# A change to a kernel

A Trainium2 kernel in raw Bass. Each change is traced through the code before it is run; then its result is given, and at the end why.

## The inputs

The reference program's inputs, by name, type and shape:

~~~text
L0_attn_hidden_states: float32 [16, 256, 128]
L0_attn_Wq: float32 [128, 128]
L0_attn_bq: float32 [128]
L0_attn_Wk: float32 [128, 128]
L0_attn_bk: float32 [128]
L0_attn_Wv: float32 [128, 128]
L0_attn_bv: float32 [128]
L0_ffn_w_q: float32 [2048, 128]
L0_ffn_keys: float32 [8, 32, 2, 128]
L0_ffn_expert_down: float32 [1024, 128]
L0_ffn_expert_up: float32 [1024, 128]
L0_ffn_norm_w: float32 [128]
L1_attn_wq: float32 [128, 128]
L1_attn_wk: float32 [128, 128]
L1_attn_wv: float32 [128, 128]
L1_attn_wo: float32 [128, 128]
L1_ffn_gate_w: float32 [128, 8]
L1_ffn_w1: float32 [8, 128, 512]
L1_ffn_b1: float32 [8, 512]
L1_ffn_w2: float32 [8, 512, 128]
L1_ffn_b2: float32 [8, 128]
~~~

## The kernel

This version passes the check below. Parts that the changes do not touch are left out, as marked.

~~~python
from contextlib import ExitStack
import concourse.bass as bass
from concourse import mybir
F32 = mybir.dt.float32
BF16 = mybir.dt.bfloat16
I32 = mybir.dt.int32
U32 = mybir.dt.uint32
ALU = mybir.AluOpType
ACT = mybir.ActivationFunctionType
AX_X = mybir.AxisListType.X
P = 128
D = 128
B, S = 16, 256
TB = S // P
NT = B * TB
LAND = 64
PH, NKEYS, TOPK = 8, 32, 8
NEXP = NKEYS * NKEYS
EC = NEXP // P
NH, HD = 16, 8
NE, FF = 8, 512
# ... lines 22 to 24 left out
HB = 64
QPART = (0, 1, 2, 0, 0, 1)
# ... lines 27 to 32 stand in the diff
C_IOTA8, C_IOTAST = 1152, 1160
# ... lines 34 to 58 left out
class Marks:
    def __init__(self, eng, sem, base):
        self.eng, self.sem, self.base, self.n = eng, sem, base, 0
    def did(self, ins):
        ins.then_inc(self.sem, 1)
        self.n += 1
        return self.n
    def need(self, n):
        self.eng.wait_ge(self.sem, self.base + n)
def bc(ap, axis, n):
    ap = ap.unsqueeze(axis)
    return ap.broadcast_to([n if k == axis else s for k, s in enumerate(ap.shape)])
def build(nc, x, Wq, bq, Wk, bk, Wv, bv, w_q, keys, e_down, e_up, norm_w, wq1, wk1, wv1, wo1,
          gate_w, w1, b1, w2, b2, consts, out):
    with ExitStack() as ctx:
        def sb(name, shape, dt=F32):
            return ctx.enter_context(nc.sbuf_tensor(name, shape, dt))
        def sem(name):
            return ctx.enter_context(nc.semaphore(name))
        bank = [ctx.enter_context(nc.psum_tensor(f"bank{k}", [P, 512], F32)) for k in range(8)]
        cst = sb("cst", [P, C_STAY])
        ident = cst[:, C_IDENT:C_IDENT + P]
# ... lines 81 to 87 left out
        bqkv0 = sb("bqkv0", [P, 3 * D])
        keysT = sb("keysT", [P, 512])
        fold = sb("fold", [P, 512])
        downT = sb("downT", [P, NEXP])
        up = sb("up", [P, EC, D])
        nw = sb("nw", [P, 1])
        wqkvg1 = sb("wqkvg1", [P, 3 * D + NE])
        wo_sb = sb("wo_sb", [P, D])
        w1_sb = sb("w1_sb", [P, NE * FF])
        w2_sb = sb("w2_sb", [P, NE * FC * D])
        b1_rows = sb("b1_rows", [NE * FC, P])
# ... lines 99 to 105 stand in the diff
        mv = sb("mv", [P, TB, 2])
# ... lines 107 to 110 left out
        xrT = sb("xrT", [P, 512])
# ... lines 112 to 115 left out
        zrec = sb("zrec", [P, TB, 2])
# ... lines 117 to 120 left out
        eqT = sb("eqT", [P, TB * P])
# ... lines 122 to 135 stand in the diff
        hid = sb("hid", [P, 4, 512])
        hc = sb("hc", [P, 2, 512])
        xn1 = sb("xn1", [P, TB, D])
        xn1T = sb("xn1T", [P, TB * P])
        ra = sb("ra", [P, 2 * NH * HD])
# ... lines 141 to 146 stand in the diff
        lgf = sb("lgf", [P, TB])
# ... lines 148 to 150 left out
        split = sb("split", [P, TB, 2, NH, HB], BF16)
# ... lines 152 to 161 left out
        o_sb = sb("o_sb", [P, TB, D])
        oT = sb("oT", [P, TB * P])
# ... lines 164 to 172 left out
        tile_e = sb("tile_e", [P, ST])
# ... lines 174 to 179 stand in the diff
        yg = sb("yg", [P, 4, D])
        fin = pair[:, 0].rearrange("p (a b) c -> p a (b c)", a=4)
# ... lines 182 to 197 stand in the diff
            "f_h", "f_y_ps", "f_y", "final")}
# ... lines 199 to 203 left out
        def since(e, which, i, per, n):
            if isinstance(i, int) and i * per + n - per <= 0:
                return
# ... lines 207 to 213 stand in the diff
            sp.dma_start(cst[:], consts[:, 0:C_STAY]).then_inc(s.loaded_consts, 16)
            sp.dma_start(sel_rows, consts[:, C_SEL:C_ALL]).then_inc(s.loaded_consts, 16)
            xv = x.rearrange("b (t p) d -> p (b t) d", p=P)
            xs_ = xall[:].rearrange("p (n d) -> p n d", d=D)
            for q in range(4):
                sp.dma_start(xs_[:, q * 8:(q + 1) * 8, :], xv[:, q * 8:(q + 1) * 8, :]).then_inc(s.loaded_x, 16)
            for k, (w, b) in enumerate(((Wq, bq), (Wk, bk), (Wv, bv))):
                sp.dma_start(wqkv0[:, k * D:(k + 1) * D], w).then_inc(s.loaded_setup, 16)
                sp.dma_start(bqkv0[:, k * D:(k + 1) * D], b.rearrange("(o d) -> o d", o=1).broadcast_to([P, D])).then_inc(s.loaded_setup, 16)
            for k, w in enumerate((wq1, wk1, wv1)):
# ... lines 224 to 229 stand in the diff
            def store(r, k):
                sp.wait_ge(s.f_y, r * RING + (k + 1))
                sp.dma_start(ysorted[bass.ds(r * (RING * P) + k * P, P), :], ys[:, k, :]).then_inc(tile_stored[k], 16)
# ... lines 233 to 240 left out
        def _(pool):
# ... lines 242 to 252 left out
            done = 0
            while done < ST * D:
# ... lines 255 to 262 stand in the diff
                    pool.wait_ge(s.l0_mask, i * UNITS + (u + 1))
                    k = t * (PH - 1) + h
# ... lines 265 to 278 stand in the diff
                if n >= 4:
                    pool.wait_ge(s.final, n - 3)
                pool.indirect_dma_start(yg[:, n % 4, :], None, ysorted,
                                        bass.IndirectOffsetOnAxis(ap=dest_u[:, n:n + 1], axis=0)).then_inc(gathered[n % 4], 16)
        @block.tensor
        def _(pe):
            mm = pe.matmul
# ... lines 286 to 299 left out
            ins.then_inc(s.pe_setup, 1)
# ... lines 301 to 319 stand in the diff
                return ap[HB * (h % 2):HB * (h % 2) + SLOTS * HD, h // 2, :]
            def l1_score(j, h):
                if h == 0:
                    pe.wait_ge(s.l1_T, j * 4 + 4)
                if h >= RING:
                    pe.wait_ge(s.l1_max, j * NH + (h - RING + 1))
                b, q, k = bank[4 + h % RING], head(QT, h), head(KT, h)
                mm(b[:, 128:384], ident_b[:], mask_q[:], start=True, stop=False, skip_group_check=True)
                mm(b[:, 0:256], q[:, P:2 * P], k, start=False, stop=False, skip_group_check=True)
                mm(b[:, 256:384], q[:, 0:P], k[:, 0:P], start=False, stop=True,
                   skip_group_check=True).then_inc(s.l1_s_ps, 1)
            def l1_turn_max(j):
                pe.wait_ge(s.l1_nm, j + 1)
                b = bank[7][:].bitcast(BF16)
                for t in range(TB):
                    ins = pe.transpose(b[:, t * P:(t + 1) * P], nmp[:, t].rearrange("p c r -> p (c r)"), ident_b[:])
                ins.then_inc(s.l1_nmT_ps, 1)
# ... lines 337 to 343 stand in the diff
                diag = b[:, 0:512].rearrange("p (a c) -> p a c", a=2)[:, :, 0:P]
                mm(diag, ident_b[:], mask_k[:], start=True, stop=False, skip_group_check=True)
# ... lines 346 to 349 left out
                mm(b[:, 0:256], sel, nmT[half, :], start=False, stop=False, skip_group_check=True)
# ... lines 351 to 356 stand in the diff
                mm(o[:, 0, h, :], p[:, 0:P], vaug[:, 0, h, :], start=(h == 0), stop=False, skip_group_check=True)
# ... lines 358 to 389 stand in the diff
                    mm(bank[1][:, D:2 * D], kk_sb[:, t, :], kv_sb[:, t, :], start=(t == 0), stop=(t == 1))
# ... lines 391 to 465 stand in the diff
            pe.wait_ge(s.r_te, 1)
# ... lines 467 to 505 left out
        def _(act):
            def copy(o, i_):
                return act.activation(o, i_, ACT.Copy)
            act.wait_ge(s.pe_setup, 1)
            copy(keysT[:], bank[0][:]).then_inc(s.act_setup, 1)
            act.wait_ge(s.pe_setup, 2)
            for c in range(2):
                act.activation(downT[:, c * 512:(c + 1) * 512], bank[1 + c][:], ACT.Copy, scale=nw[:, 0:1]).then_inc(s.act_setup, 1)
            act.wait_ge(s.pe_setup, 3)
# ... lines 515 to 549 stand in the diff
                    act.activation(lge[:, t, :], lg[:, t, :], ACT.Exp, bias=lgneg[:, t:t + 1],
                                   accum_out=lgs[:, t:t + 1]).then_inc(s.l1_lgsum, 1)
                act.wait_ge(s.l1_qkv, j * 2 + 2)
                sp_all = split[:].rearrange("p t w h c -> p (t w h) c")
                r_all = rot[:].rearrange("p t w (h d) -> p (t w h) d", d=HD)
                copy(sp_all[:, :, 0:HD], r_all).then_inc(s.l1_part, 1)
# ... lines 556 to 566 left out
                copy(sp_all[:, :, HD:2 * HD], rest[:]).then_inc(s.l1_part, 1)
                extra(rest, 0, 1)
                extra(rest, 1, 1).then_inc(s.l1_split, 1)
            def l1_turn(j):
                for n, (t, w) in enumerate(((0, 0), (0, 1), (1, 0), (1, 1))):
# ... lines 572 to 609 stand in the diff
                    n = r * RING + k
                    e = act.value_load(tile_ei[0:1, bass.ds(n, 1)], min_val=0, max_val=NE - 1)
# ... lines 612 to 627 left out
        def _(v):
            tt, ts, stt, cp = v.tensor_tensor, v.tensor_scalar, v.scalar_tensor_tensor, v.tensor_copy
# ... lines 630 to 665 left out
            def l0_front(i, c):
                norm_stats(c, i, 2)
                for w in range(2):
                    for t in range(TB):
# ... lines 670 to 722 stand in the diff
                else:
                    dst = m[:, u % RING, :]
                    last = [w for w in range(u) if w % PH and w % RING == u % RING]
                    if last:
                        w = last[-1]
                        v.wait_ge(s.l0_coef, i * (UNITS - TB) + ((w // PH) * (PH - 1) + w % PH))
# ... lines 729 to 735 stand in the diff
                        v.wait_ge(s.l0_up_ps, i * 4 + (k - 1))
                    tt(hc[:, k % 2, :], bank[1 + k % 2][:], hid[:, k, :], ALU.mult).then_inc(s.l0_hc, 1)
# ... lines 738 to 747 stand in the diff
                ins.then_inc(s.l0_xn1, 1)
            def l1_front(j, c):
                cosv = cst[:, C_COS:C_COS + S].rearrange("p (t c) -> p t c", t=TB)
# ... lines 751 to 761 stand in the diff
                    c.did(tt(r2[:, :, 0], ea[:, :, 0], eb[:, :, 1], ALU.subtract))
                    ins = tt(r2[:, :, 1], ea[:, :, 1], eb[:, :, 0], ALU.add)
                    ins.then_inc(s.l1_qkv, 1)
                    apart(v)
                    v.wait_ge(s.l1_qkv, j * 2 + (t + 1))
# ... lines 767 to 772 left out
                ts(lgneg[:], lg8[:, :, 0], -1.0, None, ALU.mult).then_inc(s.l1_lgneg, 1)
                v.wait_ge(s.l1_lgneg, j + 1)
                c.need(c.did(cp(lgf[:], lgi[:, :, 0])))
# ... lines 776 to 781 stand in the diff
                tt(rest[:], r_all, sp_all[:, :, 0:HD], ALU.subtract).then_inc(s.l1_rest, 1)
                v.wait_ge(s.l1_part, j * 2 + 2)
# ... lines 784 to 791 left out
            def l1_max(j, h):
                v.wait_ge(s.l1_s_ps, j * NH + (h + 1))
                b = bank[4 + h % RING]
                v.reduce_max(smax[:, 1, h:h + 1], b[:, 0:256], axis=AX_X)
                v.reduce_max(smax[:, 0, h:h + 1], b[:, 256:384], axis=AX_X).then_inc(s.l1_max, 1)
            def l1_nm(j, c):
                v.wait_ge(s.l1_max, j * NH + NH)
                c.need(c.did(ts(nm[:, :, :, 0], smax[:], -1.0, None, ALU.mult)))
                c.need(c.did(stt(srest[:], smax[:], -1.0, nm[:, :, :, 0], ALU.mult, ALU.subtract)))
                c.need(c.did(cp(nm[:, :, :, 1], srest[:])))
                c.need(c.did(tt(nm[:, :, :, 2], srest[:], nm[:, :, :, 1], ALU.subtract)))
                cp(nmp[:, :, 1, :], nmp[:, :, 0, :]).then_inc(s.l1_nm, 1)
            def l1_norm(j, c):
                v.wait_ge(s.l1_pv, j * NH + NH)
                o = bank[7][:, 0:TB * NH * (HD + 1)].rearrange("p (t h d) -> p t h d", t=TB, h=NH)
                c.need(c.did(v.reciprocal(orec[:], o[:, :, :, HD])))
                for t in range(TB):
# ... lines 809 to 851 stand in the diff
            c.need(c.did(cp(tot[:], bank[1][:, 0:NT * NE])))
# ... lines 853 to 920 left out
~~~

## The check

Each version is built for the chip and then run in the instruction-level simulator with its race detector on. The run must end, and the outputs must be finite and agree with the reference within bounds. A version can fail by a data race, a semaphore race, a deadlock, NaN or inf, wrong values, a read of memory that it has not written, or a refusal by the build. The simulator fills memory that was never written with NaN and refuses most reads of bytes that still belong to an earlier tile.

## Change 1, to the kernel above

~~~diff
--- before.py
+++ after.py
@@ -27,6 +27,7 @@
 KPART = (0, 1, 0, 2, 1, 0)
 UNITS = TB * PH
 RING = 3
+POOL_SUMS = tuple(u for u in range(UNITS) if u % 4)
 ZC = 256
 C_IDENT, C_POOL, C_MASKQ, C_MASKK, C_TRI = 0, 128, 256, 384, 512
 C_COS, C_SIN = 640, 896
@@ -99,7 +100,6 @@
         b1_sb = sb("b1_sb", [P, NE * FC])
         b2_sb = sb("b2_sb", [P, NE * D])
         xall = sb("xall", [P, NT * D])
-        xn1all = sb("xn1all", [P, NT * D])
         onehot = sb("onehot", [P, NT * NE])
         esum = sb("esum", [P, NT])
         st = sb("st", [P, TB, 6])
@@ -122,14 +122,15 @@
         gS = sb("gS", [P, D])
         mS = sb("mS", [P, D])
         sims = sb("sims", [P, TB, 2 * PH, NKEYS])
+        sims_next = sb("sims_next", [P, TB, 2 * PH, NKEYS])
         top = sb("top", [P, TB, 2 * PH, TOPK])
         pair = sb("pair", [P, TB, PH, TOPK * TOPK])
         best = sb("best", [P, TB, PH, TOPK])
         tau = sb("tau", [P, UNITS])
-        g = sb("g", [P, 2, NEXP])
+        g = sb("g", [P, RING, NEXP])
         m = sb("m", [P, RING, NEXP])
         coef = sb("coef", [P, TB, NEXP])
-        wqp = g[:].rearrange("p a (b d) -> p (a b) d", d=D)
+        wqp = g[:, 0:2].rearrange("p a (b d) -> p (a b) d", d=D)
         down_rows = m[:, 0, :].rearrange("p (c d) -> p c d", d=D)
         key_rows = m[:, 1, 0:512].rearrange("p (c d) -> p c d", d=D)
         sel_rows = coef[:].rearrange("p t e -> p (t e)")
@@ -141,6 +142,7 @@
         rb = sb("rb", [P, 2 * NH * HD])
         rot = sb("rot", [P, TB, 2, NH * HD])
         vaug = sb("vaug", [P, TB, NH, HD + 1])
+        vnext = sb("vnext", [P, TB, D])
         lg = sb("lg", [P, TB, NE])
         lg8 = sb("lg8", [P, TB, 8])
         lgi = sb("lgi", [P, TB, 8], U32)
@@ -174,6 +176,8 @@
         tile_ei = sb("tile_ei", [P, ST], I32)
         xs = sb("xs", [P, RING, D])
         xsT = sb("xsT", [P, RING, P])
+        back = [coef[:].rearrange("p t (n d) -> p (t n) d", d=D)[:, n, :] for n in range(NT // 2)] + \
+               [g[:, 0:2].rearrange("p t (n d) -> p (t n) d", d=D)[:, n, :] for n in range(NT // 2)]
         hT = hid[:, 0:RING, :].rearrange("p k (c q) -> p k c q", q=P)
         w1e = m[:, :, 0:FF]
         ys = hc[:, 0, 0:RING * D].rearrange("p (k d) -> p k d", d=D)
@@ -182,16 +186,17 @@
         zero = sb("zero", [P, ZC])
         tick = sb("tick", [P, 1])
         y_bank = (6, 7, 1)
+        xn1rows = nc.dram_tensor("xn1rows", [B, TB, P, D], F32, kind="Internal").ap()
         xsorted = nc.dram_tensor("xsorted", [ST * P, D], F32, kind="Internal").ap()
         ysorted = nc.dram_tensor("ysorted", [ST * P, D], F32, kind="Internal").ap()
         S_ = {n: sem(n) for n in (
             "loaded_consts", "loaded_x", "loaded_setup", "loaded_w", "pe_setup", "act_setup", "dve_setup",
-            "v_setup",
+            "v_setup", "l0_tau", "l0_simcopy", "l0_sum", "l0_own", "u_v", "q_v", "rows_back",
             "l0_v", "l0_norm", "l0_xrT_ps", "l0_xrT", "l0_qkv_ps", "l0_sim_ps", "l0_z", "l0_zmax",
             "l0_exp", "l0_sims", "l0_kv", "l0_kl_ps", "l0_kl", "l0_g_ps", "l0_g", "l0_m_ps", "l0_m",
             "l0_att_ps", "l0_att", "l0_mask", "l0_coef", "l0_down_ps", "l0_hid", "l0_cT_ps", "l0_hc",
             "l0_up_ps", "l0_x1", "l0_xn1", "l0_xn1T_ps", "l0_xn1T", "l0_kept",
-            "l1_v", "l1_qkv_ps", "l1_qkv", "l1_lgneg", "l1_lgsum", "l1_part", "l1_rest", "l1_low",
+            "l1_v", "l1_vals", "l1_qkv_ps", "l1_qkv", "l1_lgneg", "l1_lgsum", "l1_part", "l1_rest", "l1_low",
             "l1_split", "l1_T_ps", "l1_T", "l1_s_ps", "l1_max", "l1_nm", "l1_nmT_ps", "l1_nmT", "l1_p_ps", "l1_p",
             "l1_pv", "l1_o", "l1_oT_ps", "l1_oT", "l1_wo_ps", "l1_x2",
             "r_v", "zeroed", "r_rank_ps", "r_dest", "r_te", "scattered", "f_xT_ps", "f_w1", "f_xT", "f_h_ps",
@@ -207,7 +212,16 @@
             e.wait_ge(which, i * per + (n - per))
         def apart(e):
             e.wait_ge(s.dve_setup, 1)
-        N_L0V, N_L1V = 71, 23
+        def rounds(e, body):
+            def at(i):
+                body(*(b if 0 <= b < B else None for b in (i + 1, i, i - 1, i - 2)))
+            for i in range(-1, 3):
+                at(i)
+            with e.Fori(3, B - 1) as i:
+                body(i + 1, i, i - 1, i - 2)
+            for i in range(B - 1, B + 2):
+                at(i)
+        N_L0V, N_UV, N_L1V, N_QV = 31, 19, 22, 1
         block = ctx.enter_context(nc.Block())
         @block.sync
         def _(sp):
@@ -224,6 +238,19 @@
                 sp.dma_start(wqkvg1[:, k * D:(k + 1) * D], w).then_inc(s.loaded_setup, 16)
             sp.dma_start(wqkvg1[:, 3 * D:], gate_w).then_inc(s.loaded_setup, 16)
             sp.dma_start(wo_sb[:], wo1).then_inc(s.loaded_setup, 16)
+            def keep_rows(a):
+                sp.wait_ge(s.l0_xn1, a + 1)
+                sp.dma_start(xn1rows[bass.ds(a, 1)].rearrange("b t p d -> p (b t) d") if not isinstance(a, int) else
+                             xn1rows[a:a + 1].rearrange("b t p d -> p (b t) d"), xn1[:]).then_inc(s.l0_kept, 16)
+            keep_rows(0)
+            with sp.Fori(1, B) as a:
+                keep_rows(a)
+            sp.wait_ge(s.l0_kept, 16 * B)
+            sp.wait_ge(s.l1_x2, B + 1)
+            for h in range(2):
+                dst = (coef[:] if h == 0 else g[:, 0:2]).rearrange("p t (n d) -> p (t n) d", d=D)
+                src = xn1rows[h * (B // 2):(h + 1) * (B // 2)].rearrange("b t p d -> p (b t) d")
+                sp.dma_start(dst, src).then_inc(s.rows_back, 16)
             sp.wait_ge(s.scattered, 16 * NT)
             for k in range(RING):
                 sp.dma_start(xs[:, k, :], xsorted[k * P:(k + 1) * P, :]).then_inc(tile_loaded[k], 16)
@@ -255,8 +282,26 @@
                 n = min(ZC, ST * D - done)
                 pool.dma_start(xz[:, done:done + n], zero[:, 0:n]).then_inc(s.zeroed, 16)
                 done += n
-            def layer0(i):
+            def masks(i):
+                def sums(u):
+                    tu, hu = u // PH, u % PH
+                    sm = sims[:, tu].rearrange("p (h s) k -> p h s k", s=2)
+                    if u == POOL_SUMS[0]:
+                        pool.wait_ge(s.l0_simcopy, i + 1)
+                    if u >= RING:
+                        pool.wait_ge(s.l0_mask, i * UNITS + (u - RING + 1))
+                    else:
+                        since(pool, s.l0_mask, i, UNITS, UNITS - RING + u + 1)
+                    pool.tensor_tensor(g[:, u % RING, :].rearrange("p (a b) -> p a b", a=NKEYS),
+                                       bc(sm[:, hu, 0, :], 2, NKEYS), bc(sm[:, hu, 1, :], 1, NKEYS),
+                                       ALU.add).then_inc(s.l0_sum, 1)
                 for u in range(UNITS):
+                    if u == 0:
+                        for w in POOL_SUMS:
+                            if w <= 1:
+                                sums(w)
+                    if u + 2 in POOL_SUMS and u + 2 > 1:
+                        sums(u + 2)
                     t, h = u // PH, u % PH
                     if h == 0:
                         continue
@@ -265,14 +310,15 @@
                     if h > 1:
                         pool.wait_ge(s.l0_coef, i * (UNITS - TB) + (k - 1))
                     pool.tensor_tensor(coef[:, t, :], coef[:, t, :], m[:, u % RING, :], ALU.add).then_inc(s.l0_coef, 1)
-            layer0(0)
+            masks(0)
             with pool.Fori(1, B) as i:
-                layer0(i)
+                masks(i)
             pool.wait_ge(s.zeroed, 16 * -(-ST * D // ZC))
             pool.wait_ge(s.r_dest, 1)
+            pool.wait_ge(s.rows_back, 32)
             for n in range(NT):
                 pool.indirect_dma_start(xsorted, bass.IndirectOffsetOnAxis(ap=dest_u[:, n:n + 1], axis=0),
-                                        xn1all[:, n * D:(n + 1) * D], None).then_inc(s.scattered, 16)
+                                        back[n], None).then_inc(s.scattered, 16)
             for k in range(RING):
                 pool.wait_ge(tile_stored[k], 16 * (ST // RING))
             for n in range(NT):
@@ -301,19 +347,27 @@
             pe.wait_ge(s.act_setup, 5)
             pe.wait_ge(s.dve_setup, 1)
             pe.wait_ge(s.loaded_setup, 16 * 11)
-            def l1_front(j):
+            def l1_front(j, f, m_):
                 pe.wait_ge(s.l0_xn1T, j + 1)
-                pe.wait_ge(s.l1_x2, j + 1)
-                for t in range(TB):
-                    mm(bank[7 - t][:, 0:3 * D + NE], xn1T[:, t * P:(t + 1) * P], wqkvg1[:], start=True,
+                if f is not None:
+                    pe.wait_ge(s.l0_z, f + 1)
+                elif m_ is not None:
+                    pe.wait_ge(s.l0_hid, m_ * 4 + 4)
+                for t in range(TB):
+                    mm(bank[1 + t][:, 0:3 * D + NE], xn1T[:, t * P:(t + 1) * P], wqkvg1[:], start=True,
                        stop=True).then_inc(s.l1_qkv_ps, 1)
-            def l1_turn(j):
-                pe.wait_ge(s.l1_split, j * 4 + 4)
-                pe.wait_ge(s.l1_qkv, j * 2 + 2)
-                for n, (t, w) in enumerate(((0, 0), (0, 1), (1, 0), (1, 1))):
+            def l1_turn(j, q, which):
+                for n in which:
+                    ww, tt_ = n % 2, n // 2
+                    if n == which[0]:
+                        pe.wait_ge(s.l1_split, j * 4 + 4)
+                        if q is not None:
+                            pe.wait_ge(s.l1_p, q * NH + NH)
+                    if n == 3 and q is not None:
+                        pe.wait_ge(s.l1_o, q + 1)
                     b = bank[4 + n][:].bitcast(BF16)
                     for c in range(NH // 2):
-                        src = split[:, t, w, 2 * c:2 * c + 2, :].rearrange("p h c -> p (h c)")
+                        src = split[:, tt_, ww, 2 * c:2 * c + 2, :].rearrange("p h c -> p (h c)")
                         ins = pe.transpose(b[:, c * P:(c + 1) * P], src, ident_b[:])
                     ins.then_inc(s.l1_T_ps, 1)
             def head(ap, h):
@@ -337,7 +391,6 @@
             def l1_prob(j, h):
                 if h == 0:
                     pe.wait_ge(s.l1_nmT, j + 1)
-                    pe.wait_ge(s.l1_max, j * NH + NH)
                 if h >= RING:
                     pe.wait_ge(s.l1_p, j * NH + (h - RING + 1))
                 b, q, k = bank[4 + h % RING], head(QT, h), head(KT, h)
@@ -351,6 +404,8 @@
                 mm(b[:, 256:384], sel, nmT[half, P:2 * P], start=False, stop=True,
                    skip_group_check=True).then_inc(s.l1_p_ps, 1)
             def l1_values(j, h):
+                if h == 0:
+                    pe.wait_ge(s.l1_vals, j + 1)
                 pe.wait_ge(s.l1_p, j * NH + (h + 1))
                 o = bank[7][:, 0:TB * NH * (HD + 1)].rearrange("p (t h d) -> p t h d", t=TB, h=NH)
                 p = pT[:, h % RING, :]
@@ -358,32 +413,41 @@
                 mm(o[:, 1, h, :], p[:, P:2 * P], vaug[:, 0, h, :], start=False, stop=False, skip_group_check=True)
                 mm(o[:, 1, h, :], p[:, 2 * P:3 * P], vaug[:, 1, h, :], start=False, stop=(h == NH - 1),
                    skip_group_check=True).then_inc(s.l1_pv, 1)
-            def l1_out(j):
+            def l1_out(j, f):
                 pe.wait_ge(s.l1_o, j + 1)
-                for t in range(TB):
-                    ins = pe.transpose(bank[7][:, t * P:(t + 1) * P], o_sb[:, t, :], ident)
+                if f is not None:
+                    pe.wait_ge(s.l0_sims, f * TB + 2)
+                for t in range(TB):
+                    ins = pe.transpose(bank[0][:, t * P:(t + 1) * P], o_sb[:, t, :], ident)
                 ins.then_inc(s.l1_oT_ps, 1)
                 pe.wait_ge(s.l1_oT, j + 1)
                 for t in range(TB):
-                    ins = mm(bank[6][:, t * P:(t + 1) * P], oT[:, t * P:(t + 1) * P], wo_sb[:], start=True, stop=True)
+                    ins = mm(bank[3][:, t * P:(t + 1) * P], oT[:, t * P:(t + 1) * P], wo_sb[:], start=True, stop=True)
                 ins.then_inc(s.l1_wo_ps, 1)
-            def l0_front(i):
-                pe.wait_ge(s.l0_norm, i + 1)
-                since(pe, s.l0_xn1T, i, 1, 1)
+            def l0_turn(f):
+                pe.wait_ge(s.l0_norm, f + 1)
+                if not isinstance(f, int) or f > 3:
+                    pe.wait_ge(s.l1_oT, f - 3)
                 for w in range(2):
                     for t in range(TB):
                         ins = pe.transpose(bank[0][:, (w * TB + t) * P:(w * TB + t + 1) * P], xr[:, w, t, :], ident)
                 ins.then_inc(s.l0_xrT_ps, 1)
-                pe.wait_ge(s.l0_xrT, i + 1)
-                since(pe, s.l0_x1, i, 1, 1)
+            def l0_project(f, m_, a):
+                pe.wait_ge(s.l0_xrT, f + 1)
+                if m_ is not None:
+                    pe.wait_ge(s.l0_hid, m_ * 4 + 4)
                 for t in range(TB):
                     mm(bank[1 + t][:, 0:3 * D], xrT[:, t * P:(t + 1) * P], wqkv0[:], start=True,
                        stop=True).then_inc(s.l0_qkv_ps, 1)
-                for t in range(TB):
-                    mm(bank[3 - 3 * t][:], xrT[:, (TB + t) * P:(TB + t + 1) * P], fold[:], start=True,
+                if a is not None:
+                    pe.wait_ge(s.l0_xn1T, a + 1)
+                for t in range(TB):
+                    mm(bank[3 * t][:], xrT[:, (TB + t) * P:(TB + t + 1) * P], fold[:], start=True,
                        stop=True).then_inc(s.l0_sim_ps, 1)
-            def l0_attention(i):
-                pe.wait_ge(s.l0_kv, i + 1)
+            def l0_attention_1(f, a):
+                pe.wait_ge(s.l0_kv, f + 1)
+                if a is not None:
+                    pe.wait_ge(s.l1_qkv, a * 2 + 2)
                 for t in range(TB):
                     mm(bank[1][0:LAND, 0:D], pool_mat[:, t, :], kk_sb[:, t, :], start=(t == 0), stop=(t == 1))
                 for t in range(TB):
@@ -391,75 +455,110 @@
                 for t in range(TB):
                     ins = pe.transpose(bank[2][:, t * P:(t + 1) * P], ez[:, t, 0, :], ident)
                 ins.then_inc(s.l0_kl_ps, 1)
-                pe.wait_ge(s.l0_kl, i * 3 + 3)
+            def l0_attention_2(f):
+                pe.wait_ge(s.l0_kl, f * 3 + 3)
                 mm(bank[2][:, 0:D], klS[:], klS[:], start=True, stop=True).then_inc(s.l0_g_ps, 1)
-                pe.wait_ge(s.l0_g, i + 1)
+            def l0_attention_3(f):
+                pe.wait_ge(s.l0_g, f + 1)
                 mm(bank[1][:, 0:D], gS[:], hS[:], start=True, stop=True).then_inc(s.l0_m_ps, 1)
-                pe.wait_ge(s.l0_m, i + 1)
+            def l0_attention_4(f):
+                pe.wait_ge(s.l0_m, f + 1)
                 for t in range(TB):
                     ins = mm(bank[2][:, t * P:(t + 1) * P], eqT[:, t * P:(t + 1) * P], mS[:], start=True, stop=True)
                 ins.then_inc(s.l0_att_ps, 1)
-            def l0_down(i):
+            def l0_down(i, a):
+                if a is not None:
+                    pe.wait_ge(s.l0_hc, a * 4 + 4)
+                else:
+                    pe.wait_ge(s.l0_m, i + 1)
+                    pe.wait_ge(s.l0_att, i + 1)
                 for c in range(EC // 2):
-                    if c:
-                        pe.wait_ge(s.l0_hid, i * 4 + c)
-                    for a in range(2):
-                        e = 2 * c + a
-                        ins = mm(bank[1][:, a * 256:(a + 1) * 256], downT[:, e * P:(e + 1) * P], xrT[:, 256:512],
-                                 start=True, stop=True)
+                    if c >= 2:
+                        pe.wait_ge(s.l0_hid, i * 4 + (c - 1))
+                    for h in range(2):
+                        e = 2 * c + h
+                        ins = mm(bank[1 + c % 2][:, h * 256:(h + 1) * 256], downT[:, e * P:(e + 1) * P],
+                                 xrT[:, 256:512], start=True, stop=True)
                     ins.then_inc(s.l0_down_ps, 1)
-            def l0_up(i):
-                pe.wait_ge(s.l0_coef, i * (UNITS - TB) + (UNITS - TB))
-                pe.wait_ge(s.l0_hid, i * 4 + 4)
+            def l0_up(a, m_):
+                pe.wait_ge(s.l0_coef, a * (UNITS - TB) + (UNITS - TB))
+                if m_ is not None:
+                    pe.wait_ge(s.l0_m, m_ + 1)
+                    pe.wait_ge(s.l0_att, m_ + 1)
+                if not isinstance(a, int) or a:
+                    pe.wait_ge(s.l1_qkv, a * 2)
+                    pe.wait_ge(s.l1_x2, a)
                 for c in range(EC // 2 + 1):
                     if c < EC // 2:
                         if c >= 2:
-                            pe.wait_ge(s.l0_hc, i * 4 + (c - 1))
-                        for a in range(2):
+                            pe.wait_ge(s.l0_hc, a * 4 + (c - 1))
+                        for h in range(2):
                             for t in range(TB):
-                                e = 2 * c + a
-                                ins = pe.transpose(bank[1 + c % 2][:, (a * TB + t) * P:(a * TB + t + 1) * P],
+                                e = 2 * c + h
+                                ins = pe.transpose(bank[1 + c % 2][:, (h * TB + t) * P:(h * TB + t + 1) * P],
                                                    coef[:, t, e * P:(e + 1) * P], ident)
                         ins.then_inc(s.l0_cT_ps, 1)
                     if c >= 1:
-                        pe.wait_ge(s.l0_hc, i * 4 + c)
-                        for a in range(2):
+                        pe.wait_ge(s.l0_hc, a * 4 + c)
+                        for h in range(2):
                             for t in range(TB):
-                                e = 2 * (c - 1) + a
+                                e = 2 * (c - 1) + h
                                 ins = mm(bank[3][:, t * P:(t + 1) * P],
-                                         hc[:, (c - 1) % 2, (a * TB + t) * P:(a * TB + t + 1) * P], up[:, e, :],
+                                         hc[:, (c - 1) % 2, (h * TB + t) * P:(h * TB + t + 1) * P], up[:, e, :],
                                          start=(e == 0 and t == 0), stop=(e == EC - 1), skip_group_check=True)
                         ins.then_inc(s.l0_up_ps, 1)
-                pe.wait_ge(s.l0_xn1, i + 1)
-                for t in range(TB):
-                    ins = pe.transpose(bank[0][:, t * P:(t + 1) * P], xn1[:, t, :], ident)
+            def l0_turn_x1(a):
+                pe.wait_ge(s.l0_xn1, a + 1)
+                for t in range(TB):
+                    ins = pe.transpose(bank[3][:, t * P:(t + 1) * P], xn1[:, t, :], ident)
                 ins.then_inc(s.l0_xn1T_ps, 1)
-            def body(i, j):
-                if j is not None:
-                    l1_front(j)
-                if i is not None:
-                    l0_front(i)
-                if j is not None:
-                    l1_turn(j)
-                if i is not None:
-                    l0_attention(i)
-                    l0_down(i)
-                if j is not None:
+            def l1_heads(q, first, last):
+                if q is None:
+                    return
+                for h in range(first, last + 1):
+                    l1_prob(q, h)
+                    if h:
+                        l1_values(q, h - 1)
+                if last == NH - 1:
+                    l1_values(q, NH - 1)
+            def body(f, m_, a, q):
+                if a is not None:
+                    l0_up(a, m_)
+                if m_ is not None:
+                    l0_down(m_, a)
+                if f is not None:
+                    l0_turn(f)
+                l1_heads(q, 0, 1)
+                if a is not None:
+                    l0_turn_x1(a)
+                if f is not None:
+                    l0_project(f, m_, a)
+                l1_heads(q, 2, 4)
+                if a is not None:
+                    l1_front(a, f, m_)
+                l1_heads(q, 5, 8)
+                if f is not None:
+                    l0_attention_1(f, a)
+                l1_heads(q, 9, 9)
+                if f is not None:
+                    l0_attention_2(f)
+                l1_heads(q, 10, 10)
+                if f is not None:
+                    l0_attention_3(f)
+                l1_heads(q, 11, 12)
+                if f is not None:
+                    l0_attention_4(f)
+                l1_heads(q, 13, 15)
+                if a is not None:
+                    l1_turn(a, q, (0, 1, 2))
+                if q is not None:
+                    l1_out(q, f)
+                if a is not None:
+                    l1_turn(a, q, (3,))
                     for h in range(NH):
-                        l1_score(j, h)
-                    l1_turn_max(j)
-                    for h in range(NH + 1):
-                        if h < NH:
-                            l1_prob(j, h)
-                        if h:
-                            l1_values(j, h - 1)
-                    l1_out(j)
-                if i is not None:
-                    l0_up(i)
-            body(0, None)
-            with pe.Fori(1, B) as i:
-                body(i, i - 1)
-            body(None, B - 1)
+                        l1_score(a, h)
+                    l1_turn_max(a)
+            rounds(pe, body)
             pe.wait_ge(s.l1_x2, B + 1)
             mm(bank[0][:, 0:NT * NE], cst[:, C_TRI:C_TRI + P], onehot[:], start=True, stop=True)
             mm(bank[1][:, 0:NT * NE], ones[:], onehot[:], start=True, stop=True).then_inc(s.r_rank_ps, 1)
@@ -515,35 +614,41 @@
             copy(b1_sb[:], bank[3][:, 0:NE * FC]).then_inc(s.act_setup, 1)
             act.wait_ge(s.pe_setup, 4)
             act.activation(fold[:], bank[4][:], ACT.Copy, scale=nw[:, 0:1]).then_inc(s.act_setup, 1)
-            def l0_front(i):
-                act.wait_ge(s.l0_xrT_ps, i + 1)
+            def l0_simcopy(i):
+                since(act, s.l0_mask, i, UNITS, UNITS)
+                copy(sims[:], sims_next[:]).then_inc(s.l0_simcopy, 1)
+            def l0_turned(f):
+                act.wait_ge(s.l0_xrT_ps, f + 1)
                 copy(xrT[:], bank[0][:]).then_inc(s.l0_xrT, 1)
-                for t in range(TB):
-                    act.wait_ge(s.l0_sim_ps, i * TB + (t + 1))
-                    copy(sims[:, t].rearrange("p g k -> p (g k)"), bank[3 - 3 * t][:]).then_inc(s.l0_sims, 1)
+            def l0_sims(f):
+                since(act, s.l0_tau, f, 1, 1)
+                for t in range(TB):
+                    act.wait_ge(s.l0_sim_ps, f * TB + (t + 1))
+                    copy(sims_next[:, t].rearrange("p g k -> p (g k)"), bank[3 * t][:]).then_inc(s.l0_sims, 1)
             def l0_exp(i):
                 act.wait_ge(s.l0_zmax, i + 1)
                 for t in range(TB):
                     for w in range(2):
                         act.activation(ez[:, t, w, :], z[:, t, w, :], ACT.Exp, bias=zmax[:, t, w:w + 1],
                                        accum_out=zsum[:, t, w:w + 1]).then_inc(s.l0_exp, 1)
-            def l0_attention(i):
+            def l0_attention_1(i):
                 act.wait_ge(s.l0_kl_ps, i + 1)
                 copy(klS[:], bank[1][0:LAND, 0:D]).then_inc(s.l0_kl, 1)
                 copy(hS[:], bank[1][:, D:2 * D]).then_inc(s.l0_kl, 1)
                 copy(eqT[:], bank[2][:, 0:TB * P]).then_inc(s.l0_kl, 1)
+            def l0_attention_2(i):
                 act.wait_ge(s.l0_g_ps, i + 1)
                 copy(gS[:], bank[2][:, 0:D]).then_inc(s.l0_g, 1)
+            def l0_attention_3(i):
                 act.wait_ge(s.l0_m_ps, i + 1)
                 copy(mS[:], bank[1][:, 0:D]).then_inc(s.l0_m, 1)
             def l0_down(i):
                 for c in range(EC // 2):
                     act.wait_ge(s.l0_down_ps, i * 4 + (c + 1))
-                    act.activation(hid[:, c, :], bank[1][:], ACT.Gelu).then_inc(s.l0_hid, 1)
-            def l0_end(i):
+                    act.activation(hid[:, c, :], bank[1 + c % 2][:], ACT.Gelu).then_inc(s.l0_hid, 1)
+            def l0_turned_x1(i):
                 act.wait_ge(s.l0_xn1T_ps, i + 1)
-                copy(xn1T[:], bank[0][:, 0:TB * P]).then_inc(s.l0_xn1T, 1)
-                copy(xn1all[:, bass.ds(i * (TB * D), TB * D)], xn1[:].rearrange("p t d -> p (t d)")).then_inc(s.l0_kept, 1)
+                copy(xn1T[:], bank[3][:, 0:TB * P]).then_inc(s.l0_xn1T, 1)
             def l1_split(j):
                 for t in range(TB):
                     act.wait_ge(s.l1_lgneg, j + 1)
@@ -572,38 +677,53 @@
                     act.wait_ge(s.l1_T_ps, j * 4 + (n + 1))
                     copy((QT, KT)[w][:, :, t * P:(t + 1) * P],
                          bank[4 + n][:].bitcast(BF16).rearrange("p (c q) -> p c q", q=P)).then_inc(s.l1_T, 1)
-            def l1_prob(j):
+            def l1_turn_max(j):
                 act.wait_ge(s.l1_nmT_ps, j + 1)
                 copy(nmT[:], bank[7][:].bitcast(BF16)[:, 0:TB * P]).then_inc(s.l1_nmT, 1)
-                for h in range(NH):
-                    act.wait_ge(s.l1_p_ps, j * NH + (h + 1))
+            def l1_heads(q, first, last):
+                if q is None:
+                    return
+                for h in range(first, last + 1):
+                    act.wait_ge(s.l1_p_ps, q * NH + (h + 1))
                     if h >= RING:
-                        act.wait_ge(s.l1_pv, j * NH + (h - RING + 1))
+                        act.wait_ge(s.l1_pv, q * NH + (h - RING + 1))
                     act.activation(pT[:, h % RING, :], bank[4 + h % RING][:, 0:384], ACT.Exp).then_inc(s.l1_p, 1)
             def l1_out(j):
                 act.wait_ge(s.l1_oT_ps, j + 1)
-                copy(oT[:], bank[7][:, 0:TB * P]).then_inc(s.l1_oT, 1)
-            def body(i, j):
-                if i is not None:
-                    l0_front(i)
-                if j is not None:
-                    l1_split(j)
-                if i is not None:
-                    l0_exp(i)
-                if j is not None:
-                    l1_turn(j)
-                if i is not None:
-                    l0_attention(i)
-                    l0_down(i)
-                if j is not None:
-                    l1_prob(j)
-                    l1_out(j)
-                if i is not None:
-                    l0_end(i)
-            body(0, None)
-            with act.Fori(1, B) as i:
-                body(i, i - 1)
-            body(None, B - 1)
+                copy(oT[:], bank[0][:, 0:TB * P]).then_inc(s.l1_oT, 1)
+            def body(f, m_, a, q):
+                if m_ is not None:
+                    l0_simcopy(m_)
+                    l0_down(m_)
+                if f is not None:
+                    l0_turned(f)
+                l1_heads(q, 0, 1)
+                if a is not None:
+                    l0_turned_x1(a)
+                if f is not None:
+                    l0_sims(f)
+                l1_heads(q, 2, 4)
+                if f is not None:
+                    l0_exp(f)
+                l1_heads(q, 5, 5)
+                if a is not None:
+                    l1_split(a)
+                l1_heads(q, 6, 8)
+                if f is not None:
+                    l0_attention_1(f)
+                l1_heads(q, 9, 9)
+                if f is not None:
+                    l0_attention_2(f)
+                l1_heads(q, 10, 10)
+                if f is not None:
+                    l0_attention_3(f)
+                l1_heads(q, 11, 15)
+                if q is not None:
+                    l1_out(q)
+                if a is not None:
+                    l1_turn(a)
+                    l1_turn_max(a)
+            rounds(act, body)
             act.wait_ge(s.r_te, 1)
             def sorted_tiles(r):
                 for k in range(RING):
@@ -670,53 +790,62 @@
                         ins = ts(xr[:, w, t, :], xall[:, bass.ds(i * (TB * D) + t * D, D)], mv[:, t, 0:1],
                                  sc[:, w, t:t + 1], ALU.subtract, ALU.mult)
                 ins.then_inc(s.l0_norm, 1)
-            def l0_softmax(i, c):
+            def l0_softmax_1(i, c):
                 for t in range(TB):
                     v.wait_ge(s.l0_qkv_ps, i * TB + (t + 1))
-                    a = c.did(tt(z[:, t].rearrange("p w d -> p (w d)"), bank[1 + t][:, 0:3 * D], bqkv0[:], ALU.add))
-                c.need(a)
+                    ins = tt(z[:, t].rearrange("p w d -> p (w d)"), bank[1 + t][:, 0:3 * D], bqkv0[:], ALU.add)
+                ins.then_inc(s.l0_z, 1)
+                v.wait_ge(s.l0_z, i + 1)
                 for t in range(TB):
                     a = c.did(v.reduce_max(zmax[:, t, :], z[:, t, 0:2, :], axis=AX_X))
                 c.need(a)
                 ts(zmax[:], zmax[:], -1.0, None, ALU.mult).then_inc(s.l0_zmax, 1)
+            def l0_softmax_2(i, c):
                 v.wait_ge(s.l0_exp, i * 4 + 4)
                 c.need(c.did(v.reciprocal(zrec[:], zsum[:])))
                 for t in range(TB):
                     a = c.did(ts(kk_sb[:, t, :], ez[:, t, 1, :], zrec[:, t, 1:2], None, ALU.mult))
                 c.need(a)
                 tt(kv_sb[:], kk_sb[:], z[:, :, 2, :], ALU.mult).then_inc(s.l0_kv, 1)
-            def l0_topk(i, c):
-                for t in range(TB):
-                    apart(v)
-                    v.wait_ge(s.l0_sims, i * TB + (t + 1))
-                    for q in range(2 * PH):
-                        ins = v.max(top[:, t, q, :], sims[:, t, q, :])
-                    a = c.did(ins)
-                c.need(a)
-                for t in range(TB):
-                    tp = top[:, t].rearrange("p (h s) k -> p h s k", s=2)
-                    a = c.did(tt(pair[:, t].rearrange("p h (a b) -> p h a b", a=TOPK), bc(tp[:, :, 0, :], 3, TOPK),
-                                 bc(tp[:, :, 1, :], 2, TOPK), ALU.add))
-                c.need(a)
+            def l0_topk(i, c, t):
+                apart(v)
+                v.wait_ge(s.l0_sims, i * TB + (t + 1))
+                for q in range(2 * PH):
+                    ins = v.max(top[:, t, q, :], sims_next[:, t, q, :])
+                c.need(c.did(ins))
+                tp = top[:, t].rearrange("p (h s) k -> p h s k", s=2)
+                c.need(c.did(tt(pair[:, t].rearrange("p h (a b) -> p h a b", a=TOPK), bc(tp[:, :, 0, :], 3, TOPK),
+                                bc(tp[:, :, 1, :], 2, TOPK), ALU.add)))
                 carry_wait()
-                for t in range(TB):
-                    for h in range(PH):
-                        ins = v.max(best[:, t, h, :], pair[:, t, h, :])
-                    a = c.did(ins)
-                c.need(a)
-                c.need(c.did(ts(tau[:], best[:, :, :, TOPK - 1].rearrange("p t h -> p (t h)"), 0.0, None, ALU.max)))
+                for h in range(PH):
+                    ins = v.max(best[:, t, h, :], pair[:, t, h, :])
+                c.did(ins)
+            def l0_tau(i, c):
+                since(v, s.l0_mask, i, UNITS, UNITS)
+                c.need(c.n)
+                ts(tau[:], best[:, :, :, TOPK - 1].rearrange("p t h -> p (t h)"), 0.0, None,
+                   ALU.max).then_inc(s.l0_tau, 1)
             def l0_attention(i, c):
                 v.wait_ge(s.l0_att_ps, i + 1)
                 for t in range(TB):
                     xt = xall[:, bass.ds(i * (TB * D) + t * D, D)]
-                    a = c.did(stt(xt, bank[2][:, t * P:(t + 1) * P], zrec[:, t, 0:1], xt, ALU.mult, ALU.add))
-                return a
-            def l0_unit(i, c, u):
+                    ins = stt(xt, bank[2][:, t * P:(t + 1) * P], zrec[:, t, 0:1], xt, ALU.mult, ALU.add)
+                ins.then_inc(s.l0_att, 1)
+            def l0_unit(i, u):
                 t, h = u // PH, u % PH
                 sm = sims[:, t].rearrange("p (h s) k -> p h s k", s=2)
-                gu = g[:, u % 2, :]
-                c.need(c.did(tt(gu.rearrange("p (a b) -> p a b", a=NKEYS), bc(sm[:, h, 0, :], 2, NKEYS),
-                                bc(sm[:, h, 1, :], 1, NKEYS), ALU.add)))
+                gu = g[:, u % RING, :]
+                if u in POOL_SUMS:
+                    v.wait_ge(s.l0_sum, i * len(POOL_SUMS) + (POOL_SUMS.index(u) + 1))
+                else:
+                    if u == 0:
+                        v.wait_ge(s.l0_simcopy, i + 1)
+                        v.wait_ge(s.l0_tau, i + 1)
+                    else:
+                        v.wait_ge(s.l0_mask, i * UNITS + (u - RING + 1))
+                    tt(gu.rearrange("p (a b) -> p a b", a=NKEYS), bc(sm[:, h, 0, :], 2, NKEYS),
+                       bc(sm[:, h, 1, :], 1, NKEYS), ALU.add).then_inc(s.l0_own, 1)
+                    v.wait_ge(s.l0_own, i * (UNITS - len(POOL_SUMS)) + (u // 4 + 1))
                 if h == 0:
                     dst = coef[:, t, :]
                     since(v, s.l0_cT_ps, i, 4, 4)
@@ -729,7 +858,7 @@
                     else:
                         since(v, s.l0_coef, i, UNITS - TB, UNITS - TB)
                 stt(dst, gu, tau[:, u:u + 1], gu, ALU.is_ge, ALU.mult).then_inc(s.l0_mask, 1)
-            def l0_up(i, c):
+            def l0_up_1(i, c):
                 for k in range(EC // 2):
                     v.wait_ge(s.l0_cT_ps, i * 4 + (k + 1))
                     if k >= 2:
@@ -738,10 +867,11 @@
                 v.wait_ge(s.l0_up_ps, i * 4 + 4)
                 xt = xall[:, bass.ds(i * (TB * D), TB * D)]
                 tt(xt, xt, bank[3][:, 0:TB * P], ALU.add).then_inc(s.l0_x1, 1)
+            def l0_up_2(i, c):
                 apart(v)
                 v.wait_ge(s.l0_x1, i + 1)
                 norm_stats(c, i, 1)
-                since(v, s.l0_kept, i, 1, 1)
+                since(v, s.l0_kept, i, 16, 16)
                 for t in range(TB):
                     ins = ts(xn1[:, t, :], xall[:, bass.ds(i * (TB * D) + t * D, D)], mv[:, t, 0:1],
                              sc[:, 0, t:t + 1], ALU.subtract, ALU.mult)
@@ -751,11 +881,11 @@
                 sinv = cst[:, C_SIN:C_SIN + S].rearrange("p (t c) -> p t c", t=TB)
                 for t in range(TB):
                     v.wait_ge(s.l1_qkv_ps, j * TB + (t + 1))
-                    src = bank[7 - t][:, 0:256].rearrange("p (c e) -> p c e", e=2)
+                    src = bank[1 + t][:, 0:256].rearrange("p (c e) -> p c e", e=2)
                     c.did(tt(ra[:].rearrange("p (c e) -> p c e", e=2), src, bc(cosv[:, t], 2, 2), ALU.mult))
                     a = c.did(tt(rb[:].rearrange("p (c e) -> p c e", e=2), src, bc(sinv[:, t], 2, 2), ALU.mult))
-                    c.did(cp(vaug[:, t, :, 0:HD], bank[7 - t][:, 256:384].rearrange("p (h d) -> p h d", d=HD)))
-                    b_ = c.did(cp(lg[:, t, :], bank[7 - t][:, 384:384 + NE]))
+                    c.did(cp(vnext[:, t, :], bank[1 + t][:, 256:384]))
+                    b_ = c.did(cp(lg[:, t, :], bank[1 + t][:, 384:384 + NE]))
                     c.need(b_)
                     r2 = rot[:, t].rearrange("p w (c e) -> p (w c) e", e=2)
                     ea, eb = (y[:].rearrange("p (c e) -> p c e", e=2) for y in (ra, rb))
@@ -776,6 +906,7 @@
                 for t in range(TB):
                     a = c.did(ts(onehot[:, bass.ds(j * (TB * NE) + t * NE, NE)], cst[:, C_IOTA8:C_IOTA8 + NE],
                              lgf[:, t:t + 1], None, ALU.is_equal))
+            def l1_rest(j, c):
                 v.wait_ge(s.l1_part, j * 2 + 1)
                 sp_all = split[:].rearrange("p t w h c -> p (t w h) c")
                 r_all = rot[:].rearrange("p t w (h d) -> p (t w h) d", d=HD)
@@ -809,43 +940,69 @@
                     ins = tt(o_sb[:, t].rearrange("p (h d) -> p h d", d=HD), o[:, t, :, 0:HD],
                              bc(orec[:, t], 2, HD), ALU.mult)
                 ins.then_inc(s.l1_o, 1)
-            def l1_out(j, c):
+            def l1_values(j):
+                cp(vaug[:, :, :, 0:HD].rearrange("p t h d -> p (t h) d"),
+                   vnext[:].rearrange("p t (h d) -> p (t h) d", d=HD)).then_inc(s.l1_vals, 1)
+            def l1_out(j):
                 v.wait_ge(s.l1_wo_ps, j + 1)
                 xt = xall[:, bass.ds(j * (TB * D), TB * D)]
-                tt(xt, xt, bank[6][:, 0:TB * P], ALU.add).then_inc(s.l1_x2, 1)
-            def body(i, j):
-                c0 = Marks(v, s.l0_v, i * N_L0V) if i is not None else None
-                c1 = Marks(v, s.l1_v, j * N_L1V) if j is not None else None
-                if i is not None:
-                    l0_front(i, c0)
-                if j is not None:
-                    l1_front(j, c1)
-                if i is not None:
-                    l0_softmax(i, c0)
-                    l0_topk(i, c0)
-                for u in range(UNITS):
-                    if i is not None:
-                        l0_unit(i, c0, u)
-                        if u == 2:
-                            done = l0_attention(i, c0)
-                    if j is not None:
-                        if u < 8:
-                            l1_max(j, 2 * u)
-                            l1_max(j, 2 * u + 1)
-                        if u == 7:
-                            l1_nm(j, c1)
-                if j is not None:
-                    l1_norm(j, c1)
-                    l1_out(j, c1)
-                if i is not None:
-                    c0.need(done)
-                    l0_up(i, c0)
-                assert i is None or c0.n == N_L0V
-                assert j is None or c1.n == N_L1V
-            body(0, None)
-            with v.Fori(1, B) as i:
-                body(i, i - 1)
-            body(None, B - 1)
+                tt(xt, xt, bank[3][:, 0:TB * P], ALU.add).then_inc(s.l1_x2, 1)
+            def body(f, m_, a, q):
+                cf, cu, ca, cq = (None if b is None else Marks(v, x_, b * n) for b, x_, n in
+                                  ((f, s.l0_v, N_L0V), (a, s.u_v, N_UV), (a, s.l1_v, N_L1V), (q, s.q_v, N_QV)))
+                def units(first, last):
+                    if m_ is not None:
+                        for u in range(first, last + 1):
+                            l0_unit(m_, u)
+                if a is not None:
+                    l0_up_1(a, cu)
+                units(0, 0)
+                if f is not None:
+                    l0_front(f, cf)
+                if a is not None:
+                    l0_up_2(a, cu)
+                units(1, 2)
+                if f is not None:
+                    l0_softmax_1(f, cf)
+                units(3, 3)
+                if a is not None:
+                    l1_front(a, ca)
+                if f is not None:
+                    l0_softmax_2(f, cf)
+                units(4, 4)
+                if a is not None:
+                    l1_rest(a, ca)
+                units(5, 6)
+                if f is not None:
+                    l0_topk(f, cf, 0)
+                units(7, 8)
+                if f is not None:
+                    l0_topk(f, cf, 1)
+                units(9, 10)
+                if f is not None:
+                    l0_attention(f, cf)
+                units(11, 12)
+                if q is not None:
+                    l1_norm(q, cq)
+                if a is not None:
+                    l1_values(a)
+                units(13, 13)
+                if q is not None:
+                    l1_out(q)
+                for h in range(NH):
+                    if a is not None:
+                        l1_max(a, h)
+                    if h == 5:
+                        units(14, 14)
+                    if h == 11:
+                        units(15, 15)
+                if a is not None:
+                    l1_nm(a, ca)
+                if f is not None:
+                    l0_tau(f, cf)
+                for c, n in ((cf, N_L0V), (cu, N_UV), (ca, N_L1V), (cq, N_QV)):
+                    assert c is None or c.n == n, [x_ and x_.n for x_ in (cf, cu, ca, cq)]
+            rounds(v, body)
             c = Marks(v, s.r_v, 0)
             v.wait_ge(s.r_rank_ps, 1)
             cp(rank[:], bank[0][:, 0:NT * NE])
~~~

### Trace

1. Hunks in order.
- `POOL_SUMS` = units with u%4≠0 (12 of 16).
- `xn1all` goes (16 KiB per partition); `sims_next` (+4 KiB) and `vnext` (+1 KiB) arrive, `g` grows by 4 KiB.
- `back` views `coef` and `g[:, 0:2]`; `xn1rows` is new in DRAM; new semaphores.
- `rounds` runs `body(i+1, i, i-1, i-2)`; the Marks constants are split.
- SP stores `xn1` rows and reloads them; Pool takes sums; PE, ACT and DVE bodies are reordered, with bank moves: qkv1 to 1/2, x1 turn to 3, wo to 3, oT to 0, second sims to 3, down alternating 1/2.

2. Space: 4+1+4−16 = −7 KiB, so it shrinks. `rounds`: i=-1..2, 3..14, 15..17. f covers 0..15 (i=-1..14) and q covers 0..15 (i=2..17). No block is missed.

3. Marks. `l0_v`: softmax_1 has 2, softmax_2 has 3, topk 3 per t = 6, which leaves 20 for `norm_stats(…,2)`. The old 71 was 20 + 7 + 7 + 16 + 2 + 19, so the last `norm_stats` is 19 = `N_UV`. 23 becomes 22 + 1 (the reciprocal in `l1_norm`). The asserts agree.

4. `g`, three slots. Pool at step u issues `sums(u+2)`, waiting for mask u, meaning unit u−1, the last user of slot (u+2)%3. For u=3: mask 1, slot 0, unit 0. Across blocks, u=1 waits 16i−1 (units 0..14; slot 1's last user is 13), and u=2 waits 16i (needs 14). DVE's own u=4 waits for mask 2 (unit 1, slot 1), 8 for mask 6, 12 for mask 10. u=0 waits `l0_tau`, issued after all 16 earlier masks. Counts: `i*12+index+1` and `i*4+u//4+1` match the increments. Pool adds unit u only after issuing sums(u+2), whose wait is an earlier mask, so no cycle.

5. `sims`: `l0_simcopy(i)` waits 16i masks, and every mask follows its sum. `sims_next`: ACT overwrites after `l0_tau` ≥ f, which follows `c.need(c.n)` over all topk reads. Does ACT's own read of `sims_next` have an order after its write? Its exps follow the copies on a FIFO engine; DVE waits `l0_exp`, gives `l0_kv`, PE gives `l0_kl_ps`, ACT waits for that before the next round. Closed by that chain.

6. Banks 1/2 in one round: up(a), down(m), project(f), front(a), attention(f).
- up waits `l0_m`, `l0_att` ≥ m+1 and `l1_qkv` ≥ 2a: last round's attention and qkv1 are read.
- down waits `l0_hc` 4a+4, or at i=0 `l0_m`/`l0_att`.
- project waits `l0_hid` 4m+4; front waits `l0_z` f+1; attention waits `l1_qkv` 2a+2, which comes after `vnext` and `lg` are copied (`c.need(b_)`).
- Round 16 has m None: banks 1/2 were last used by front(14), covered by `l1_qkv` ≥ 30; front(15) follows the `l0_hc` waits inside `l0_up`.

7. Bank 3: up sum, x1 turn, sims t=1, wo.
- The turn waits `l0_xn1`, after x1 has read the sum. Sims wait `l0_xn1T`. wo follows `l0_sims` 2f+2, and with f None follows front's `l0_xn1T`.
- up(a) waits `l1_x2` ≥ a. The final wait of B+1 for 16 blocks implies one initial increment (its line is left out), so a means wo(a−2) is read; a−2 = (i−1)−2 is last round's q. Match.
- Rounds 1 and 2 have no earlier `l1_out`, so is sims t=1 read before up? `l0_att` ≥ m+1 comes from DVE after both topk calls, which waited `l0_sims`. Closed.
- Round 17: wo(15) follows `l1_o` 16, issued after DVE's `l1_out(14)`.

8. Bank 0: `l0_turn(f)` waits `l1_oT` ≥ f−3, which is q=f−4, last round's. Early rounds are covered by `l0_att` as in step 7. Sims t=0 follow `l0_xrT`; oT follows `l0_sims`.

9. Banks 4–7. `l1_turn` 0..2 wait `l1_p` 16q+16; n=3 waits `l1_o`. Scores wait `l1_T`. The removed `l1_max` wait in `l1_prob` is implied, since `l1_nmT` follows `l1_nm`, which waits 16 maxima. QT/KT are rewritten only after PE's transposes, which come after prob 15 in PE order; the Trainium skill's TensorE page has matmuls complete in program order.

10. `vaug`: DVE's `l1_values(a)` follows `l1_norm(q)` (all `l1_pv` of q), so the old values are consumed; PE waits `l1_vals` q+1 next round. `vnext` was needed through `b_` before the read.

11. `hid`: ACT rewrites in `l0_down(m)`, whose PE part waits `l0_hc` 4a+4. DVE's read of hid(a) in `l0_up_1` has no direct wait, but PE's project waited `l0_hid` and DVE waited `l0_qkv_ps` that round; for a=15 the pair is `l1_front` and `l1_qkv_ps`. `xrT`: down(m) precedes turn(f) on PE, and ACT overwrites after `l0_xrT_ps`.

12. `xall`: the removed `c.need(done)` ordered attention before x1. Now `l0_up` waits `l0_att`, and DVE waits `l0_cT_ps`. For a=15 the wait ≥16 stood in round 15. Closed. `xr`: rewritten after DVE saw the earlier `l0_qkv_ps`.

13. Row store: DMA a waits `l0_xn1` a+1; DVE writes xn1(a) after `l0_kept` 16a, so one DMA is in flight on that semaphore and a full multiple of 16 means landed, as the Trainium skill's DMA page requires. Reload waits 256 and `l1_x2` 17; coef's last reader, up(15), and g's last mask precede that. Shapes: [128,16,128] both sides, n = 2b+t. Pool waits 32, the total of both. PE's earlier turn of xn1(a−1) precedes `l1_qkv_ps`, which DVE waited.

14. Cycles? ACT: simcopy, down, turned, heads 0–1, x1 turned, sims, heads 2–4, exp, head 5, split, heads 6–8, attention 1… PE heads 5–8 wait for exps held behind split(a), which waits for DVE's `l1_rest`; DVE reaches it after `l0_softmax_2` (ACT's exp is earlier) and unit 4. Then PE att2 needs `l0_kl`, behind exp 8, whose prob 8 is issued before att1. att3 needs `l0_g`, behind exp 9, with prob 9 before att2. values 11 needs exp 11, behind attention 3, issued before prob 11. DVE's `l0_attention` and `l1_norm` wait on PE work that needs nothing later from DVE. `l1_out(q)` needs `l1_o`, given just before. No cycle. heads: exp h waits pv h−2, issued before prob h waits matter.

15. Operands: Pool's new adds read and write SBUF only. `vaug` merging (t h) has strides 144 and 9, mergeable. Hidden remnants are `carry_wait` and lines 784 to 791, now inside `l1_rest`; the printed lines give them no new duty.

16. Forecast: nothing found fails. The riskiest new access is bank 3 passing from wo to the next up sum; `pe.wait_ge(s.l1_x2, a)` closes it, with `l0_att` covering the first rounds. The version is expected to pass; the remaining doubt sits in the left-out lines.

Verdict before the run: it passes the check (chance of passing: 85 in 100).

### Result

The version passed the check.

## Why change 1 passed

A near version failed with a data race:

~~~text
RaceCondition: Single-core race (core 0)
WRITE(tau) without proper synchronization with prior op READ(tau) which is DVE instruction #206, but this WRITE is only synchronized with DVE instructions through #205.
Prior Instruction I-4287 : DVE TensorScalarPtr wait:S[l0_coef]>=9 out=[dt.float32@m_set+1024:[[3072, 128], [1, 1024]]] in=[dt.float32@g_set+1024:[[3072, 128], [1, 1024]], dt.float32@tau_set+13:[[16, 128], [1, 1]], dt.float32@g_set+1024:[[3072, 128], [1, 1024]]] op0=AluOpType.is_ge reverse0=False op1=AluOpType.mult reverse1=False apply_transpose=False is_tensor_scalar_addr=False is_scalar_tensor_tensor=True is_tensor_tensor_scan=False negate_second_output=False  update:S[l0_mask]++1
[cut]
~~~

From that version to this one:

~~~diff
--- before.py
+++ after.py
@@ -822,4 +822,5 @@
                 c.did(ins)
             def l0_tau(i, c):
+                since(v, s.l0_mask, i, UNITS, UNITS)
                 c.need(c.n)
                 ts(tau[:], best[:, :, :, TOPK - 1].rearrange("p t h -> p (t h)"), 0.0, None,
~~~

The easiest place to break is `tau`. In one round DVE reads it in the units of block m and then overwrites it for block f = m+1. The guard is `since(v, s.l0_mask, i, UNITS, UNITS)`, a wait for `l0_mask` at 16f, which covers all sixteen units of block f−1.

The near version lacks that line. Its message names the read of `tau_set+13` with `l0_coef]>=9`. Unit 13 of block 0 gives that wait, from w = 10: 7 + 2 = 9. `c.need(c.n)` only covers the second topk mark, which precedes unit 13. The other waits reach unit 12: unit 15 waits for Pool's sum, and `sums(15)` waited for mask 13. That fits "only synchronized with DVE instructions through #205". Units 13 to 15 stay uncovered, and the message shows the first.

The rule comes from the message: the checker demands synchronization, a wait or an explicit drain, for a write after a read even between two compute instructions of DVE. In the old kernel every `l0_mask` fed `l0_coef`, then PE's `l0_cT_ps`, which DVE awaited before the next block's `tau`; the change moves the `tau` write ahead of that chain. The other risks close as traced: bank 3 by `pe.wait_ge(s.l1_x2, a)` and `l0_att`, the row reload by `l0_kept` at 256. The simulator pass says nothing of the chip.

The trace in hindsight. The forecast was right. Steps 4 to 14 decided it by closing the slots, banks and waits. 

The gap is `tau`: step 4 says `l0_tau` is "issued after all 16 earlier masks", which is true of issue, but the write over `tau` was never tested and the added `since` was not quoted. Completion rests on that line.

Recounted and correct: 20+7+7+16+2+19 = 71, 20+2+3+6 = 31, −7 KiB, a−2 for bank 3, f−4 for bank 0.

Step 7 infers the initial `l1_x2` increment, and steps 3 and 15 lean on left-out lines (`norm_stats`, `carry_wait`); the pass settles these doubts for the checker only.

To carry over. When a pipelining change writes a block's buffer in the round that still reads the previous block's, find the wait that covers the last reader, on the same engine too: a mark taken before those reads does not cover them in this checker.
